# Value projection moved from the shared ps_misc bank to ps_scores[1] for units 2 and up, with a half-major value layout and re-placed waits

A Trainium2 kernel in raw Bass, reviewed for correctness before it was run.

## The reference

~~~python
import numpy as np
import jax
import jax.numpy as jnp
def _softmax(x, axis=-1):
    return jax.nn.softmax(x, axis=axis)
def _gelu(x):
    return jax.nn.gelu(x, approximate=True)
def _silu(x):
    return jax.nn.silu(x)
def _sigmoid(x):
    return jax.nn.sigmoid(x)
def _layernorm(x, axis=-1, eps=1e-05):
    m = jnp.mean(x, axis=axis, keepdims=True)
    v = jnp.var(x, axis=axis, keepdims=True)
    return (x - m) / jnp.sqrt(v + eps)
def _scatter_add(tgt, idx, src, axis=0):
    return tgt.at[idx].add(src)
def _segment_sum(src, seg, n):
    return jax.ops.segment_sum(src, seg, n)
kernel_name = 'mk_conv_seq_d2_conv_nchw128_r2_a7c1d2'
def setup_inputs(seed: int=0):
    np.random.seed(seed)
    _w = jnp.asarray
    def _rec_inputs():
        import jax
        import jax.numpy as jnp
        _gk = jax.random.key(seed)
        x = -0.0005207 + 1.001 * jax.random.normal(jax.random.fold_in(_gk, 1), (4, 64, 32, 32), jnp.float32)
        return x
    x = _rec_inputs()
    def _L0_conv_setup():
        import jax, jax.numpy as jnp
        import numpy as np
        EPS = 1e-05
        GROUPS = 32
        def group_norm(x, w, b):
            B, C, H, W = x.shape
            g = x.reshape(B, GROUPS, C // GROUPS, H, W)
            mean = g.mean(axis=(2, 3, 4), keepdims=True)
            var = g.var(axis=(2, 3, 4), keepdims=True)
            g = (g - mean) * jax.lax.rsqrt(var + EPS)
            g = g.reshape(B, C, H, W)
            return g * w[None, :, None, None] + b[None, :, None, None]
        key = jax.random.key(seed)
        ks = jax.random.split(key, 8)
        B, C, H, W = (4, 64, 32, 32)
        s = 1.0 / np.sqrt(C)
        return {'x': jax.random.normal(ks[0], (B, C, H, W), jnp.float32), 'norm_w': jax.random.normal(ks[1], (C,), jnp.float32), 'norm_b': jax.random.normal(ks[2], (C,), jnp.float32), 'Wq': jax.random.normal(ks[3], (C, C), jnp.float32) * s, 'bq': jnp.zeros((C,), jnp.float32), 'Wk': jax.random.normal(ks[4], (C, C), jnp.float32) * s, 'bk': jnp.zeros((C,), jnp.float32), 'Wv': jax.random.normal(ks[5], (C, C), jnp.float32) * s, 'bv': jnp.zeros((C,), jnp.float32), 'Wo': jax.random.normal(ks[6], (C, C), jnp.float32) * s, 'bo': jnp.zeros((C,), jnp.float32)}
    _L0_conv_all = _L0_conv_setup()
    _L0_conv_in = {k: v for k, v in _L0_conv_all.items() if k in ('norm_w', 'norm_b', 'Wq', 'bq', 'Wk', 'bk', 'Wv', 'bv', 'Wo', 'bo')}
    del _L0_conv_all
    def _L1_conv_setup():
        import jax, jax.numpy as jnp
        import numpy as np
        C = 64
        NUM_GROUPS = 32
        EPS = 1e-06
        def group_norm(x, gamma, beta):
            N, Cc, H, W = x.shape
            xg = x.reshape(N, NUM_GROUPS, -1)
            mean = xg.mean(axis=-1, keepdims=True)
            var = ((xg - mean) ** 2).mean(axis=-1, keepdims=True)
            xn = ((xg - mean) * jax.lax.rsqrt(var + EPS)).reshape(N, Cc, H, W)
            return xn * gamma[None, :, None, None] + beta[None, :, None, None]
        def conv1x1(x, w, b):
            return jnp.einsum('nchw,oc->nohw', x, w) + b[None, :, None, None]
        key = jax.random.key(seed)
        ks = jax.random.split(key, 11)
        s = 1.0 / np.sqrt(C)
        return {'x': jax.random.normal(ks[0], (4, C, 32, 32), dtype=jnp.float32), 'gamma': jnp.ones((C,), jnp.float32), 'beta': jnp.zeros((C,), jnp.float32), 'wq': jax.random.normal(ks[1], (C, C), jnp.float32) * s, 'bq': jnp.zeros((C,), jnp.float32), 'wk': jax.random.normal(ks[2], (C, C), jnp.float32) * s, 'bk': jnp.zeros((C,), jnp.float32), 'wv': jax.random.normal(ks[3], (C, C), jnp.float32) * s, 'bv': jnp.zeros((C,), jnp.float32), 'wo': jax.random.normal(ks[4], (C, C), jnp.float32) * s, 'bo': jnp.zeros((C,), jnp.float32)}
    _L1_conv_all = _L1_conv_setup()
    _L1_conv_in = {k: v for k, v in _L1_conv_all.items() if k in ('gamma', 'beta', 'wq', 'bq', 'wk', 'bk', 'wv', 'bv', 'wo', 'bo')}
    del _L1_conv_all
    return {'x': x, 'L0_conv_norm_w': _L0_conv_in['norm_w'], 'L0_conv_norm_b': _L0_conv_in['norm_b'], 'L0_conv_Wq': _L0_conv_in['Wq'], 'L0_conv_bq': _L0_conv_in['bq'], 'L0_conv_Wk': _L0_conv_in['Wk'], 'L0_conv_bk': _L0_conv_in['bk'], 'L0_conv_Wv': _L0_conv_in['Wv'], 'L0_conv_bv': _L0_conv_in['bv'], 'L0_conv_Wo': _L0_conv_in['Wo'], 'L0_conv_bo': _L0_conv_in['bo'], 'L1_conv_gamma': _L1_conv_in['gamma'], 'L1_conv_beta': _L1_conv_in['beta'], 'L1_conv_wq': _L1_conv_in['wq'], 'L1_conv_bq': _L1_conv_in['bq'], 'L1_conv_wk': _L1_conv_in['wk'], 'L1_conv_bk': _L1_conv_in['bk'], 'L1_conv_wv': _L1_conv_in['wv'], 'L1_conv_bv': _L1_conv_in['bv'], 'L1_conv_wo': _L1_conv_in['wo'], 'L1_conv_bo': _L1_conv_in['bo']}
def reference(x, L0_conv_norm_w, L0_conv_norm_b, L0_conv_Wq, L0_conv_bq, L0_conv_Wk, L0_conv_bk, L0_conv_Wv, L0_conv_bv, L0_conv_Wo, L0_conv_bo, L1_conv_gamma, L1_conv_beta, L1_conv_wq, L1_conv_bq, L1_conv_wk, L1_conv_bk, L1_conv_wv, L1_conv_bv, L1_conv_wo, L1_conv_bo):
    import jax
    import jax.numpy as jnp
    def _L0_conv_ref(x, norm_w, norm_b, Wq, bq, Wk, bk, Wv, bv, Wo, bo):
        import jax, jax.numpy as jnp
        import numpy as np
        EPS = 1e-05
        GROUPS = 32
        def group_norm(x, w, b):
            B, C, H, W = x.shape
            g = x.reshape(B, GROUPS, C // GROUPS, H, W)
            mean = g.mean(axis=(2, 3, 4), keepdims=True)
            var = g.var(axis=(2, 3, 4), keepdims=True)
            g = (g - mean) * jax.lax.rsqrt(var + EPS)
            g = g.reshape(B, C, H, W)
            return g * w[None, :, None, None] + b[None, :, None, None]
        B, C, H, W = x.shape
        h = group_norm(x, norm_w, norm_b)
        h = h.transpose(0, 2, 3, 1)
        q = jnp.einsum('bhwc,cd->bhwd', h, Wq) + bq
        k = jnp.einsum('bhwc,cd->bhwd', h, Wk) + bk
        v = jnp.einsum('bhwc,cd->bhwd', h, Wv) + bv
        N = H * W
        qf = q.reshape(B, N, C)
        kf = k.reshape(B, N, C)
        vf = v.reshape(B, N, C)
        scores = jnp.einsum('bnc,bmc->bnm', qf, kf) * C ** (-0.5)
        attn = jax.nn.softmax(scores, axis=-1)
        o = jnp.einsum('bnm,bmc->bnc', attn, vf)
        o = jnp.einsum('bnc,cd->bnd', o, Wo) + bo
        o = o.reshape(B, H, W, C).transpose(0, 3, 1, 2)
        return x + o
    def _L1_conv_ref(x, gamma, beta, wq, bq, wk, bk, wv, bv, wo, bo):
        import jax, jax.numpy as jnp
        import numpy as np
        C = 64
        NUM_GROUPS = 32
        EPS = 1e-06
        def group_norm(x, gamma, beta):
            N, Cc, H, W = x.shape
            xg = x.reshape(N, NUM_GROUPS, -1)
            mean = xg.mean(axis=-1, keepdims=True)
            var = ((xg - mean) ** 2).mean(axis=-1, keepdims=True)
            xn = ((xg - mean) * jax.lax.rsqrt(var + EPS)).reshape(N, Cc, H, W)
            return xn * gamma[None, :, None, None] + beta[None, :, None, None]
        def conv1x1(x, w, b):
            return jnp.einsum('nchw,oc->nohw', x, w) + b[None, :, None, None]
        N, Cc, H, W = x.shape
        L = H * W
        xn = group_norm(x, gamma, beta)
        q = conv1x1(xn, wq, bq).reshape(N, Cc, L)
        k = conv1x1(xn, wk, bk).reshape(N, Cc, L)
        v = conv1x1(xn, wv, bv).reshape(N, Cc, L)
        scale = 1.0 / jnp.sqrt(jnp.asarray(Cc, x.dtype))
        scores = jnp.einsum('ncl,ncm->nlm', q, k) * scale
        weights = jax.nn.softmax(scores, axis=-1)
        attn = jnp.einsum('nlm,ncm->ncl', weights, v).reshape(N, Cc, H, W)
        return x + conv1x1(attn, wo, bo)
    def _gn(v, G=32, eps=1e-05):
        B_, C_, H_, W_ = v.shape
        g = v.reshape(B_, G, C_ // G, H_, W_)
        m = jnp.mean(g, axis=(2, 3, 4), keepdims=True)
        s = jnp.var(g, axis=(2, 3, 4), keepdims=True)
        return ((g - m) / jnp.sqrt(s + eps)).reshape(v.shape)
    def _ln_c(v, eps=1e-06):
        m = jnp.mean(v, axis=1, keepdims=True)
        s = jnp.var(v, axis=1, keepdims=True)
        return (v - m) / jnp.sqrt(s + eps)
    def _ln_t(v, eps=1e-05):
        m = jnp.mean(v, axis=-1, keepdims=True)
        s = jnp.var(v, axis=-1, keepdims=True)
        return (v - m) / jnp.sqrt(s + eps)
    def _to_tokens(v):
        B_, C_, H_, W_ = v.shape
        return v.reshape(B_, C_, H_ * W_).transpose(0, 2, 1)
    def _from_tokens(t, like):
        B_, C_, H_, W_ = like.shape
        return t.transpose(0, 2, 1).reshape(B_, C_, H_, W_)
    x = _L0_conv_ref(x, L0_conv_norm_w, L0_conv_norm_b, L0_conv_Wq, L0_conv_bq, L0_conv_Wk, L0_conv_bk, L0_conv_Wv, L0_conv_bv, L0_conv_Wo, L0_conv_bo)
    x = _L1_conv_ref(x, L1_conv_gamma, L1_conv_beta, L1_conv_wq, L1_conv_bq, L1_conv_wk, L1_conv_bk, L1_conv_wv, L1_conv_bv, L1_conv_wo, L1_conv_bo)
    return x
_drawn_inputs = setup_inputs
def setup_inputs(seed=0):
    import zlib
    import numpy as np
    out = dict(_drawn_inputs(seed))
    spreads = {'L0_conv_bq': (0.0, 0.389),
     'L0_conv_bk': (0.0, 0.8),
     'L0_conv_bv': (0.0, 0.1),
     'L0_conv_bo': (0.0, 0.1),
     'L1_conv_gamma': (1.0, 0.2),
     'L1_conv_beta': (0.0, 0.1),
     'L1_conv_bq': (0.0, 0.8),
     'L1_conv_bk': (0.0, 0.8),
     'L1_conv_bv': (0.0, 0.1),
     'L1_conv_bo': (0.0, 0.1)}
    factors = {}
    for name, (base, spread) in spreads.items():
        noise = np.random.default_rng([zlib.crc32(name.encode()), seed]).standard_normal(out[name].shape)
        drawn = base * np.exp(spread * noise) if base else spread * noise
        out[name] = jnp.asarray(drawn.astype(out[name].dtype))
    for name, factor in factors.items():
        out[name] = (out[name] * factor).astype(out[name].dtype)
    return out
~~~

## The kernel before

This version passed the check below.

~~~python
from contextlib import ExitStack
import concourse.bass as bass
from concourse import mybir
ALU = mybir.AluOpType
ACT = mybir.ActivationFunctionType
AX = mybir.AxisListType
F32 = mybir.dt.float32
F32R = mybir.dt.float32r
P = 128
C = P // 2
WA = WB = 0
WQ, WK = WA, WA + C
NORM_W, NORM_B, BIAS_QK = P, P + 1, P + 2
VAL_T = P + 3
OUT_W = VAL_T + P
BIAS_O, BIAS_V = OUT_W + P, OUT_W + P + 1
LAYER_COLS = OUT_W + P + 2
EPS = (1e-5, 1e-6)
LAYERS = 2
RING = 3
LEAD = 2
EARLY = 3
CHUNKS = 4
def attention_pair(nc, x, layer_params, consts, out):
    B, _, HALF = x.shape
    N = 2 * HALF
    TILES = N // P
    UNITS = LAYERS * B
    ADDS = TILES - 1
    SCALE = float(C) ** -0.5
    JS = HALF // P
    GN = 7
    STATS = 6
    IN_PLACE = list(range(32))
    PAIRED = [lane ^ 1 for lane in IN_PLACE]
    with ExitStack() as ctx:
        def sb(name, shape, dt=F32):
            return ctx.enter_context(nc.sbuf_tensor(name, shape, dt))
        def psum(name, shape):
            return ctx.enter_context(nc.psum_tensor(name, shape, F32))
        def sem(name):
            return ctx.enter_context(nc.semaphore(name))
        xs = sb("xs", [P, (LAYERS + 1) * B * HALF])
        layer = [sb(f"layer{n}", [P, LAYER_COLS]) for n in range(LAYERS)]
        wvo = [sb(f"wvo{n}", [P, P]) for n in range(LAYERS)]
        out_const = [sb(f"out_const{n}", [P, 1]) for n in range(LAYERS)]
        bias_q = [sb(f"bias_q{n}", [P, 1]) for n in range(LAYERS)]
        bias_k = [sb(f"bias_k{n}", [P, 1]) for n in range(LAYERS)]
        ident = sb("ident", [P, P])
        ones = sb("ones", [P, C])
        ones_r = sb("ones_r", [P, P], F32R)
        minus_half = sb("minus_half", [P, 1])
        stats = sb("stats", [P, 4 * STATS])
        group = sb("group", [P, 2])
        neg_mean = sb("neg_mean", [P, 1])
        var_eps = sb("var_eps", [P, 1])
        rstd = sb("rstd", [P, 1])
        gain = sb("gain", [P, 1])
        shift = sb("shift", [P, 1])
        h = sb("h", [P, HALF])
        q_hi = [sb(f"q_hi{b}", [P, HALF], F32R) for b in range(RING)]
        q_lo = [sb(f"q_lo{b}", [P, HALF], F32R) for b in range(RING)]
        keys = [sb(f"keys{b}", [P, 2 * N], F32R) for b in range(RING)]
        q_row = [sb(f"q_row{b}", [P, HALF], F32R) for b in range(2)]
        vals = [sb(f"vals{b}", [P, HALF]) for b in range(RING)]
        neg_part = [sb(f"neg_part{b}", [P, 2 * TILES]) for b in range(2)]
        neg_max = [sb(f"neg_max{b}", [P, TILES]) for b in range(2)]
        max_rows = sb("max_rows", [TILES, P], F32R)
        probs = [sb(f"probs{t}", [P, N]) for t in range(TILES)]
        prob_sum = [sb(f"prob_sum{b}", [P, N]) for b in range(2)]
        attn = [sb(f"attn{b}", [P, HALF]) for b in range(2)]
        den = sb("den", [P, HALF])
        rden = sb("rden", [P, HALF])
        ps_scores = [psum(f"ps_scores{b}", [P, N]) for b in range(2)]
        ps_max = psum("ps_max", [P, N])
        ps_attn = psum("ps_attn", [P, HALF])
        ps_misc = psum("ps_misc", [P, HALF])
        x_in = [sem(f"x_in{b}") for b in range(B)]
        params_in = [sem(f"params_in{n}") for n in range(LAYERS)]
        consts_in = sem("consts_in")
        ones_set = sem("ones_set")
        half_set = sem("half_set")
        ones_r_set = sem("ones_r_set")
        wvo_zero = sem("wvo_zero")
        rows_zero = sem("rows_zero")
        biases_set = sem("biases_set")
        setup_mm = sem("setup_mm")
        setup_done = sem("setup_done")
        gn_step = sem("gn_step")
        var_ready = sem("var_ready")
        rstd_ready = sem("rstd_ready")
        h_ready = sem("h_ready")
        proj_mm = sem("proj_mm")
        q_hi_done = sem("q_hi_done")
        k_hi_done = sem("k_hi_done")
        q_lo_done = sem("q_lo_done")
        k_lo_done = sem("k_lo_done")
        v_mm = sem("v_mm")
        v_copied = sem("v_copied")
        x_biased = sem("x_biased")
        full_done = sem("full_done")
        k_hi_swapped = [sem(f"k_hi_swapped{b}") for b in range(RING)]
        k_lo_swapped = [sem(f"k_lo_swapped{b}") for b in range(RING)]
        max_mm = sem("max_mm")
        max_done = sem("max_done")
        max_ready = sem("max_ready")
        max_turned = sem("max_turned")
        max_staged = sem("max_staged")
        row_in = [sem(f"row_in{b}") for b in range(2)]
        scores_mm = sem("scores_mm")
        exp_done = sem("exp_done")
        pv_mm = sem("pv_mm")
        added = sem("added")
        late_added = sem("late_added")
        den_mm = sem("den_mm")
        den_copied = sem("den_copied")
        attn_copied = sem("attn_copied")
        rden_done = sem("rden_done")
        normed = sem("normed")
        final_done = sem("final_done")
        last_normed = sem("last_normed")
        last_final = sem("last_final")
        stored = sem("stored")
        full_q, full_k = attn
        LAST = UNITS - 1
        LATE = prob_sum[(LAST + 1) % 2]
        def slot(unit):
            return slice(unit * HALF, (unit + 1) * HALF)
        def chunk(c):
            return slice(c * HALF // CHUNKS, (c + 1) * HALF // CHUNKS)
        def last_half(part):
            at = (LAST + B) * HALF + part * HALF // 2
            return slice(at, at + HALF // 2)
        def halves():
            return (slice(0, HALF), slice(HALF, N))
        def last_swap(unit):
            return 32 * (unit // RING + 1)
        def last_row(unit):
            return 16 * (unit // 2 + 1)
        block = ctx.enter_context(nc.Block())
        @block.sync
        def _(sp):
            for b in range(B):
                sp.dma_start(xs[:, slot(b)], x[b]).then_inc(x_in[b], 16)
            def swap_k_hi(u):
                t = keys[u % RING]
                sp.wait_ge(k_hi_done, u + 1)
                sp.dma_start(t[0:C, N:N + HALF].bitcast(F32), t[C:P, 0:HALF].bitcast(F32)).then_inc(k_hi_swapped[u % RING], 16)
                sp.dma_start(t[C:P, N:N + HALF].bitcast(F32), t[0:C, 0:HALF].bitcast(F32)).then_inc(k_hi_swapped[u % RING], 16)
            def swap_k_lo(u):
                t = keys[u % RING]
                sp.wait_ge(k_lo_done, u + 1)
                sp.dma_start(t[0:C, N + HALF:2 * N].bitcast(F32), t[C:P, HALF:N].bitcast(F32)).then_inc(k_lo_swapped[u % RING], 16)
                sp.dma_start(t[C:P, N + HALF:2 * N].bitcast(F32), t[0:C, HALF:N].bitcast(F32)).then_inc(k_lo_swapped[u % RING], 16)
            def place_rows(u):
                sp.wait_ge(max_staged, u + 1)
                if u < 2:
                    sp.wait_ge(rows_zero, u + 1)
                rows = q_row[u % 2][0:P:C, :].bitcast(F32).rearrange("p (t n) -> p t n", t=JS)
                sp.dma_start(rows, max_rows[:, :].bitcast(F32)).then_inc(row_in[u % 2], 16)
            def store(image):
                unit = UNITS - B + image
                sp.wait_ge(final_done, unit + 1)
                sp.dma_start(out[image], xs[:, slot(unit + B)]).then_inc(stored, 16)
            swap_k_hi(0)
            swap_k_lo(0)
            swap_k_hi(1)
            place_rows(0)
            swap_k_lo(1)
            for w in range(UNITS):
                if w + 2 < UNITS:
                    swap_k_hi(w + 2)
                    swap_k_lo(w + 2)
                if w + 1 < UNITS:
                    place_rows(w + 1)
                if w > B:
                    store(w - 1 - B)
            sp.wait_ge(last_final, 1)
            sp.dma_start(out[B - 1, :, 0:HALF // 2], xs[:, last_half(0)]).then_inc(stored, 16)
            sp.wait_ge(stored, 16 * (B + 1))
        @block.gpsimd
        def _(pool):
            pool.memset(ones[:, :], 1.0).then_inc(ones_set, 1)
            pool.memset(minus_half[:, :], -0.5).then_inc(half_set, 1)
            for n in range(LAYERS):
                pool.memset(wvo[n][:, :], 0.0).then_inc(wvo_zero, 1)
            pool.memset(ones_r[:, :].bitcast(F32), 1.0).then_inc(ones_r_set, 1)
            def root(u):
                pool.wait_ge(var_ready, u + 1)
                pool.tensor_tensor(rstd[:, :], var_eps[:, :], minus_half[:, :], ALU.pow).then_inc(rstd_ready, 1)
            def add(u, t):
                pool.wait_ge(exp_done, TILES * u + t + 1)
                if t == 1:
                    if u >= 2:
                        pool.wait_ge(den_mm, u - 1)
                    first = probs[0]
                else:
                    pool.wait_ge(added, ADDS * u + t - 1)
                    first = prob_sum[u % 2]
                pool.tensor_tensor(prob_sum[u % 2][:, :], first[:, :], probs[t][:, :], ALU.add).then_inc(added, 1)
            def finish(u):
                pool.wait_ge(rden_done, CHUNKS * (u + 1))
                pool.wait_ge(attn_copied, u + 1)
                a = attn[u % 2]
                pool.tensor_tensor(a[:, :], a[:, :], rden[:, :], ALU.mult).then_inc(normed, 1)
                pool.wait_ge(normed, u + 1)
                pool.wait_ge(x_biased, u + 1)
                pool.tensor_tensor(xs[:, slot(u + B)], a[:, :], xs[:, slot(u)], ALU.add).then_inc(final_done, 1)
            def lows(u):
                pool.wait_ge(q_hi_done, u + 1)
                pool.wait_ge(full_done, 2 * u + 1)
                pool.tensor_tensor(q_lo[u][:, :], full_q[:, :], q_hi[u][:, :].bitcast(F32),
                                   ALU.subtract).then_inc(q_lo_done, 1)
                pool.wait_ge(k_hi_done, u + 1)
                pool.wait_ge(full_done, 2 * u + 2)
                pool.tensor_tensor(keys[u][:, HALF:N], full_k[:, :], keys[u][:, 0:HALF].bitcast(F32),
                                   ALU.subtract).then_inc(k_lo_done, 1)
            pool.wait_ge(half_set, 1)
            root(0)
            for b in range(2):
                pool.memset(q_row[b][:, :].bitcast(F32), 0.0).then_inc(rows_zero, 1)
            root(1)
            lows(0)
            lows(1)
            root(2)
            for w in range(UNITS):
                for t in range(1, TILES if w < LAST else EARLY):
                    if t == 4 and 0 < w < LAST - 1:
                        finish(w - 1)
                    if t == TILES - 1 and w + 3 < UNITS:
                        root(w + 3)
                    add(w, t)
        @block.scalar
        def _(act):
            for n in range(LAYERS):
                act.dma_start(layer[n][:, :], layer_params[n]).then_inc(params_in[n], 16)
            act.dma_start(ident[:, :], consts[:, 0:P]).then_inc(consts_in, 16)
            def spread_biases(n):
                act.wait_ge(params_in[n], 16)
                for rows in (slice(0, C), slice(C, P)):
                    act.activation(bias_q[n][rows, :], layer[n][0:C, BIAS_QK:BIAS_QK + 1], ACT.Copy)
                    mm = act.activation(bias_k[n][rows, :], layer[n][C:P, BIAS_QK:BIAS_QK + 1], ACT.Copy)
                mm.then_inc(biases_set, 1)
            def apply_norm(u):
                act.wait_ge(gn_step, GN * u + 7)
                if u:
                    act.wait_ge(v_mm, u)
                act.activation(h[:, :], xs[:, slot(u)], ACT.Identity, bias=shift[:, :],
                               scale=gain[:, :]).then_inc(h_ready, 1)
            def high_q(u):
                act.wait_ge(biases_set, u // B + 1)
                act.wait_ge(proj_mm, u + 1)
                act.activation(q_hi[u % RING][:, 0:HALF], ps_scores[0][:, 0:HALF], ACT.Identity,
                               bias=bias_q[u // B][:, :]).then_inc(q_hi_done, 1)
            def high_k(u):
                act.activation(keys[u % RING][:, 0:HALF], ps_scores[0][:, HALF:N], ACT.Identity,
                               bias=bias_k[u // B][:, :]).then_inc(k_hi_done, 1)
            def copy_v(u):
                act.wait_ge(v_mm, u + 1)
                act.activation(vals[u % RING][:, :], ps_misc[:, :], ACT.Copy).then_inc(v_copied, 1)
            def bias_x(u):
                act.wait_ge(setup_done, u // B + 1)
                act.wait_ge(h_ready, u + 1)
                act.activation(xs[:, slot(u)], xs[:, slot(u)], ACT.Identity,
                               bias=out_const[u // B][:, :]).then_inc(x_biased, 1)
            def stage_max(u):
                if u:
                    act.wait_ge(row_in[(u - 1) % 2], last_row(u - 1))
                act.wait_ge(max_turned, u + 1)
                act.activation(max_rows[:, :], ps_misc[0:TILES, 0:P], ACT.Copy).then_inc(max_staged, 1)
            def exp(u, t):
                act.wait_ge(scores_mm, TILES * u + t + 1)
                if u:
                    act.wait_ge(pv_mm, TILES * (u - 1) + t + 1)
                    act.wait_ge(added, ADDS * (u - 1) + max(t, 1))
                act.activation(probs[t][:, :], ps_scores[t % 2][:, :], ACT.Exp, scale=SCALE).then_inc(exp_done, 1)
            def copy_den(u):
                act.wait_ge(den_mm, u + 1)
                if u:
                    act.wait_ge(rden_done, CHUNKS * u)
                act.activation(den[:, :], ps_misc[:, :], ACT.Copy).then_inc(den_copied, 1)
            def copy_attn(u):
                act.wait_ge(pv_mm, TILES * (u + 1))
                if u >= 2:
                    act.wait_ge(normed, u - 1)
                else:
                    act.wait_ge(k_lo_done, 2)
                act.activation(attn[u % 2][:, :], ps_attn[:, :], ACT.Copy).then_inc(attn_copied, 1)
            def full(u):
                act.wait_ge(q_hi_done, u + 1)
                if u:
                    act.wait_ge(q_lo_done, u)
                act.activation(full_q[:, :], ps_scores[0][:, 0:HALF], ACT.Identity,
                               bias=bias_q[u // B][:, :]).then_inc(full_done, 1)
                if u:
                    act.wait_ge(k_lo_done, u)
                act.activation(full_k[:, :], ps_scores[0][:, HALF:N], ACT.Identity,
                               bias=bias_k[u // B][:, :]).then_inc(full_done, 1)
            def setup(n):
                act.wait_ge(setup_mm, n + 1)
                act.wait_ge(wvo_zero, n + 1)
                for half in range(2):
                    rows = slice(half * C, half * C + C)
                    act.activation(wvo[n][rows, half * C:half * C + C], ps_attn[rows, 0:C], ACT.Copy)
                act.activation(out_const[n][:, :], ps_attn[:, C:C + 1], ACT.Identity,
                               bias=layer[n][:, BIAS_O:BIAS_O + 1]).then_inc(setup_done, 1)
            def affine(u):
                p = layer[u // B]
                act.wait_ge(rstd_ready, u + 1)
                act.activation(gain[:, :], rstd[:, :], ACT.Copy,
                               scale=p[:, NORM_W:NORM_W + 1]).then_inc(gn_step, 1)
                act.wait_ge(gn_step, GN * u + 6)
                act.activation(shift[:, :], neg_mean[:, :], ACT.Identity, scale=gain[:, :],
                               bias=p[:, NORM_B:NORM_B + 1]).then_inc(gn_step, 1)
            spread_biases(0)
            setup(0)
            apply_norm(0)
            act.wait_ge(proj_mm, 1)
            high_k(0)
            full(0)
            affine(1)
            apply_norm(1)
            copy_v(0)
            high_q(1)
            high_k(1)
            full(1)
            copy_v(1)
            bias_x(0)
            bias_x(1)
            spread_biases(1)
            stage_max(0)
            setup(1)
            for w in range(UNITS):
                prep = w + 2 < UNITS
                exp(w, 0)
                exp(w, 1)
                if w:
                    copy_attn(w - 1)
                    copy_den(w - 1)
                if prep:
                    apply_norm(w + 2)
                exp(w, 2)
                exp(w, 3)
                if prep:
                    high_q(w + 2)
                    high_k(w + 2)
                    copy_v(w + 2)
                exp(w, 4)
                exp(w, 5)
                if prep:
                    bias_x(w + 2)
                if w + 1 < UNITS:
                    stage_max(w + 1)
                exp(w, 6)
                exp(w, 7)
            copy_attn(LAST)
            act.wait_ge(last_final, 2)
            act.dma_start(out[B - 1, :, HALF // 2:HALF], xs[:, last_half(1)]).then_inc(stored, 16)
        @block.vector
        def _(dve):
            def gn_group(u):
                base = GN * u
                if u:
                    dve.wait_ge(gn_step, base)
                    dve.wait_ge(rstd_ready, u)
                dve.bn_stats(stats[:, 0:STATS], xs[:, slot(u)]).then_inc(gn_step, 1)
                dve.wait_ge(gn_step, base + 1)
                dve.stream_shuffle(stats[:, STATS:2 * STATS], stats[:, 0:STATS], PAIRED).then_inc(gn_step, 1)
                dve.wait_ge(gn_step, base + 2)
                dve.stream_shuffle(stats[0:C, 2 * STATS:4 * STATS], stats[C:P, 0:2 * STATS], IN_PLACE)
                dve.stream_shuffle(stats[C:P, 2 * STATS:4 * STATS], stats[0:C, 0:2 * STATS], IN_PLACE).then_inc(gn_step, 1)
                dve.wait_ge(gn_step, base + 3)
                dve.bn_aggr(group[:, :], stats[:, :]).then_inc(gn_step, 1)
                dve.wait_ge(gn_step, base + 4)
                dve.tensor_scalar(var_eps[:, :], group[:, 1:2], EPS[u // B], None, ALU.add).then_inc(var_ready, 1)
                dve.tensor_scalar(neg_mean[:, :], group[:, 0:1], -1.0, None, ALU.mult).then_inc(gn_step, 1)
            def gn_affine(u):
                base = GN * u
                p = layer[u // B]
                dve.wait_ge(rstd_ready, u + 1)
                if u:
                    dve.wait_ge(h_ready, u)
                dve.tensor_scalar(gain[:, :], rstd[:, :], p[:, NORM_W:NORM_W + 1], None, ALU.mult).then_inc(gn_step, 1)
                dve.wait_ge(gn_step, base + 6)
                dve.tensor_scalar(shift[:, :], neg_mean[:, :], gain[:, :], p[:, NORM_B:NORM_B + 1],
                                  ALU.mult, ALU.add).then_inc(gn_step, 1)
            def low_q(u):
                dve.wait_ge(q_hi_done, u + 1)
                dve.scalar_tensor_tensor(out=q_lo[u % RING][:, :], in0=ps_scores[0][:, 0:HALF],
                                         scalar=bias_q[u // B][:, :],
                                         in1=q_hi[u % RING][:, 0:HALF].bitcast(F32),
                                         op0=ALU.add, op1=ALU.subtract).then_inc(q_lo_done, 1)
            def low_k(u):
                dve.wait_ge(k_hi_done, u + 1)
                dve.scalar_tensor_tensor(out=keys[u % RING][:, HALF:N], in0=ps_scores[0][:, HALF:N],
                                         scalar=bias_k[u // B][:, :],
                                         in1=keys[u % RING][:, 0:HALF].bitcast(F32),
                                         op0=ALU.add, op1=ALU.subtract).then_inc(k_lo_done, 1)
            def row_max(u, t, ps=ps_max):
                block_, j = divmod(t, JS)
                at = block_ * TILES + j
                dve.wait_ge(max_mm, TILES * u + t + 1)
                dve.tensor_reduce(neg_part[u % 2][:, at:at + JS + 1:JS],
                                  ps[:, :].rearrange("p (h n) -> p h n", h=2), AX.X, ALU.max,
                                  negate=True).then_inc(max_done, 1)
                if t == TILES - 1:
                    dve.wait_ge(max_done, TILES * (u + 1))
                    if u >= 2:
                        dve.wait_ge(max_turned, u - 1)
                    dve.tensor_reduce(neg_max[u % 2][:, :],
                                      neg_part[u % 2][:, :].rearrange("p (b t) -> p t b", b=2), AX.X,
                                      ALU.min).then_inc(max_ready, 1)
            def reciprocal(u, c):
                if c == 0:
                    dve.wait_ge(den_copied, u + 1)
                    if u:
                        dve.wait_ge(normed, u)
                dve.reciprocal(rden[:, chunk(c)], den[:, chunk(c)]).then_inc(rden_done, 1)
            def finish(u):
                a = attn[u % 2]
                dve.wait_ge(attn_copied, u + 1)
                dve.wait_ge(rden_done, CHUNKS * (u + 1))
                dve.tensor_tensor(a[:, :], a[:, :], rden[:, :], ALU.mult).then_inc(normed, 1)
                dve.wait_ge(normed, u + 1)
                dve.wait_ge(x_biased, u + 1)
                dve.tensor_tensor(xs[:, slot(u + B)], a[:, :], xs[:, slot(u)], ALU.add).then_inc(final_done, 1)
            def add_late(t):
                dve.wait_ge(exp_done, TILES * LAST + t + 1)
                if t == EARLY + 1:
                    dve.wait_ge(den_mm, LAST)
                    first = probs[EARLY]
                else:
                    dve.wait_ge(late_added, t - EARLY - 1)
                    first = LATE
                dve.tensor_tensor(LATE[:, :], first[:, :], probs[t][:, :], ALU.add).then_inc(late_added, 1)
            dve.wait_ge(x_in[0], 16)
            gn_group(0)
            dve.wait_ge(params_in[0], 16)
            gn_affine(0)
            dve.wait_ge(x_in[1], 16)
            gn_group(1)
            dve.wait_ge(biases_set, 1)
            dve.wait_ge(proj_mm, 1)
            dve.tensor_scalar(q_hi[0][:, :], ps_scores[0][:, 0:HALF], bias_q[0][:, :], None,
                              ALU.add).then_inc(q_hi_done, 1)
            for t in range(TILES):
                row_max(0, t, (ps_max, ps_scores[1])[t % 2])
            row_max(1, 0, ps_max)
            row_max(1, 1, ps_scores[1])
            dve.wait_ge(x_in[2], 16)
            gn_group(2)
            for b in range(3, B):
                dve.wait_ge(x_in[b], 16)
            for w in range(UNITS):
                prep = w + 2 < UNITS
                nxt = w + 1 < UNITS
                if nxt:
                    row_max(w + 1, 2)
                if prep and not w:
                    gn_affine(w + 2)
                if nxt:
                    row_max(w + 1, 3)
                if prep and w:
                    gn_affine(w + 2)
                if nxt:
                    row_max(w + 1, 4)
                if w and prep:
                    reciprocal(w - 1, 0)
                if nxt:
                    row_max(w + 1, 5)
                if w and not prep:
                    reciprocal(w - 1, 0)
                if w:
                    reciprocal(w - 1, 1)
                if prep:
                    low_q(w + 2)
                    low_k(w + 2)
                elif nxt:
                    row_max(w + 1, 6)
                if w:
                    reciprocal(w - 1, 2)
                    reciprocal(w - 1, 3)
                if prep:
                    row_max(w + 1, 6)
                if nxt:
                    row_max(w + 1, 7)
                if w >= LAST - 1:
                    finish(w - 1)
                if prep:
                    row_max(w + 2, 0)
                    row_max(w + 2, 1)
                if w + 3 < UNITS:
                    if w + 3 >= B:
                        dve.wait_ge(final_done, w + 3 - B + 1)
                    gn_group(w + 3)
                if w == LAST:
                    for t in range(EARLY + 1, TILES - 1):
                        add_late(t)
            a = attn[LAST % 2]
            dve.wait_ge(normed, LAST)
            dve.wait_ge(den_mm, UNITS)
            for c in range(CHUNKS):
                dve.reciprocal(rden[:, chunk(c)], ps_misc[:, chunk(c)]).then_inc(rden_done, 1)
            dve.wait_ge(attn_copied, UNITS)
            dve.wait_ge(x_biased, UNITS)
            dve.wait_ge(rden_done, CHUNKS * UNITS)
            for part in range(2):
                cols = slice(part * HALF // 2, (part + 1) * HALF // 2)
                dve.tensor_tensor(a[:, cols], a[:, cols], rden[:, cols], ALU.mult).then_inc(last_normed, 1)
                dve.wait_ge(last_normed, part + 1)
                dve.tensor_tensor(xs[:, last_half(part)], a[:, cols],
                                  xs[:, LAST * HALF + cols.start:LAST * HALF + cols.stop],
                                  ALU.add).then_inc(last_final, 1)
        @block.tensor
        def _(pe):
            def keep_warm(times, ps=ps_scores[1]):
                for _ in range(times):
                    pe.matmul(ps[0:C, 0:C], ones[:, :], ones[:, :], start=True, stop=True)
            def project(u):
                p = layer[u // B]
                pe.wait_ge(h_ready, u + 1)
                first, second = slice(0, C), slice(C, P)
                q, k = ps_scores[0][:, 0:HALF], ps_scores[0][:, HALF:N]
                pe.matmul(q[first, :], p[first, WQ:WQ + C], h[first, :], start=True, stop=True)
                pe.matmul(q[second, :], p[second, WQ:WQ + C], h[second, :], start=True, stop=True)
                pe.matmul(k[second, :], p[first, WK:WK + C], h[first, :], start=True, stop=True)
                pe.matmul(k[first, :], p[second, WK:WK + C], h[second, :], start=True, stop=True).then_inc(proj_mm, 1)
            def project_v(u):
                for j in range(JS):
                    cols = slice(j * P, (j + 1) * P)
                    mm = pe.matmul(ps_misc[:, cols], h[:, cols], wvo[u // B][:, :], start=True, stop=True)
                mm.then_inc(v_mm, 1)
            def max_scores(u, t, ps=ps_max):
                block_, j = divmod(t, JS)
                q, k = q_hi[u % RING], keys[u % RING]
                if t == 0:
                    pe.wait_ge(q_hi_done, u + 1)
                    pe.wait_ge(k_hi_done, u + 1)
                elif t == JS:
                    pe.wait_ge(k_hi_swapped[u % RING], last_swap(u))
                mine, cols = slice(j * P, (j + 1) * P), slice(block_ * N, block_ * N + HALF)
                pe.matmul(ps[:, 0:HALF], q[0:C, mine], k[0:C, cols], start=True, stop=True)
                pe.matmul(ps[:, HALF:N], q[C:P, mine], k[C:P, cols], start=True, stop=True).then_inc(max_mm, 1)
            def turn_max(u):
                pe.wait_ge(max_ready, u + 1)
                pe.transpose(ps_misc[0:TILES, 0:P], neg_max[u % 2][:, :], ident[:, :]).then_inc(max_turned, 1)
            def scores(u, t):
                q, ql, k, row = q_hi[u % RING], q_lo[u % RING], keys[u % RING], q_row[u % 2]
                if t == 0:
                    pe.wait_ge(k_lo_swapped[u % RING], last_swap(u))
                    pe.wait_ge(q_lo_done, u + 1)
                g = TILES * u + t
                if g >= 2:
                    pe.wait_ge(exp_done, g - 1)
                ps = ps_scores[t % 2]
                n, j = divmod(t, JS)
                a, b = (1 - n) * N + j * P, n * N + j * P
                top, low = slice(0, C), slice(C, P)
                left, right = ps[:, 0:HALF], ps[:, HALF:N]
                pe.matmul(left, k[top, a:a + P], q[top, 0:HALF], start=True, stop=False)
                pe.matmul(right, k[low, b:b + P], q[low, 0:HALF], start=True, stop=False)
                pe.matmul(left, k[top, a:a + P], ql[top, :], start=False, stop=False)
                pe.matmul(right, k[low, b:b + P], ql[low, :], start=False, stop=False)
                pe.matmul(left, k[top, a + HALF:a + HALF + P], q[top, 0:HALF], start=False, stop=False)
                pe.matmul(right, k[low, b + HALF:b + HALF + P], q[low, 0:HALF], start=False, stop=False)
                if t == 0:
                    pe.wait_ge(row_in[u % 2], last_row(u))
                pe.matmul(left, ones_r[top, :], row[top, :], start=False, stop=True)
                pe.matmul(right, ones_r[low, :], row[low, :], start=False, stop=True).then_inc(scores_mm, 1)
            def values(u, t):
                if t == 0:
                    pe.wait_ge(v_copied, u + 1)
                    if u:
                        pe.wait_ge(attn_copied, u)
                pe.wait_ge(exp_done, TILES * u + t + 1)
                n, j = divmod(t, JS)
                v = vals[u % RING][:, j * P + n * C:j * P + n * C + C]
                for half, cols in enumerate(halves()):
                    mm = pe.matmul(ps_attn[half * C:(half + 1) * C, :], v, probs[t][:, cols],
                                   start=(t == 0), stop=(t == TILES - 1))
                mm.then_inc(pv_mm, 1)
            def denominators(u):
                pe.wait_ge(added, ADDS * (u + 1))
                for half, cols in enumerate(halves()):
                    mm = pe.matmul(ps_misc[half * C:(half + 1) * C, :], ones[:, :], prob_sum[u % 2][:, cols],
                                   start=True, stop=True)
                mm.then_inc(den_mm, 1)
            def denominators_last(part):
                if part == 0:
                    pe.wait_ge(den_copied, LAST)
                    pe.wait_ge(added, ADDS * LAST + EARLY - 1)
                elif part == 1:
                    pe.wait_ge(exp_done, TILES * UNITS)
                else:
                    pe.wait_ge(late_added, TILES - EARLY - 2)
                summed = (prob_sum[LAST % 2], probs[TILES - 1], LATE)[part]
                for half, cols in enumerate(halves()):
                    mm = pe.matmul(ps_misc[half * C:(half + 1) * C, :], ones[:, :], summed[:, cols],
                                   start=(part == 0), stop=(part == 2))
                if part == 2:
                    mm.then_inc(den_mm, 1)
            def setup(n):
                p = layer[n]
                pe.wait_ge(params_in[n], 16)
                if n:
                    pe.wait_ge(setup_done, n)
                pe.matmul(ps_attn[:, 0:C], p[0:C, VAL_T:VAL_T + P], p[0:C, OUT_W:OUT_W + C], start=True, stop=True)
                pe.matmul(ps_attn[:, C:C + 1], p[0:C, OUT_W:OUT_W + P], p[0:C, BIAS_V:BIAS_V + 1],
                          start=True, stop=True).then_inc(setup_mm, 1)
            pe.wait_ge(ones_set, 1)
            keep_warm(20)
            setup(0)
            keep_warm(12)
            project(0)
            keep_warm(5)
            max_scores(0, 0, ps_max)
            max_scores(0, 1, ps_scores[1])
            pe.wait_ge(setup_done, 1)
            project_v(0)
            pe.wait_ge(max_done, 1)
            max_scores(0, 2, ps_max)
            keep_warm(4, ps_attn)
            pe.wait_ge(full_done, 2)
            project(1)
            pe.wait_ge(max_done, 2)
            max_scores(0, 3, ps_scores[1])
            pe.wait_ge(max_done, 3)
            max_scores(0, 4, ps_max)
            pe.wait_ge(v_copied, 1)
            project_v(1)
            for t in range(5, TILES):
                pe.wait_ge(max_done, t - 1)
                max_scores(0, t, (ps_max, ps_scores[1])[t % 2])
                keep_warm(6, ps_attn)
            pe.wait_ge(max_done, TILES - 1)
            max_scores(1, 0, ps_max)
            setup(1)
            pe.wait_ge(consts_in, 16)
            pe.wait_ge(v_copied, 2)
            turn_max(0)
            pe.wait_ge(max_done, TILES)
            max_scores(1, 1, ps_scores[1])
            pe.wait_ge(setup_done, 2)
            keep_warm(12, ps_attn)
            pe.wait_ge(ones_r_set, 1)
            pe.wait_ge(full_done, 4)
            for w in range(UNITS):
                prep = w + 2 < UNITS
                nxt = w + 1 < UNITS
                def next_max(m):
                    if m < TILES and nxt:
                        pe.wait_ge(max_done, TILES * (w + 1) + m)
                        max_scores(w + 1, m)
                    elif m >= TILES and prep:
                        pe.wait_ge(max_done, TILES * (w + 2) + m - TILES)
                        max_scores(w + 2, m - TILES)
                if w:
                    next_max(2)
                scores(w, 0)
                if w == 0:
                    next_max(2)
                scores(w, 1)
                next_max(3)
                if w:
                    values(w - 1, 6)
                    values(w - 1, 7)
                    if prep:
                        pe.wait_ge(max_staged, w + 1)
                        denominators(w - 1)
                next_max(4)
                scores(w, 2)
                scores(w, 3)
                if w and not prep:
                    pe.wait_ge(max_staged, min(w + 1, UNITS))
                    denominators(w - 1)
                next_max(5)
                if prep:
                    pe.wait_ge(exp_done, TILES * w + 3)
                    project(w + 2)
                    if w:
                        pe.wait_ge(den_copied, w)
                    else:
                        pe.wait_ge(max_staged, 1)
                    project_v(w + 2)
                values(w, 0)
                values(w, 1)
                next_max(6)
                if prep:
                    pe.wait_ge(q_lo_done, w + 3)
                    pe.wait_ge(k_lo_done, w + 3)
                scores(w, 4)
                scores(w, 5)
                next_max(7)
                values(w, 2)
                values(w, 3)
                if nxt:
                    if prep:
                        pe.wait_ge(v_copied, w + 3)
                    elif w:
                        pe.wait_ge(den_copied, w)
                    turn_max(w + 1)
                next_max(8)
                scores(w, 6)
                scores(w, 7)
                next_max(9)
                if w < LAST:
                    values(w, 4)
                    values(w, 5)
            denominators_last(0)
            values(LAST, 4)
            denominators_last(1)
            denominators_last(2)
            values(LAST, 5)
            values(LAST, 6)
            values(LAST, 7)
def pack_layer(np, wq, wk, bq, bk, v_rows, o_cols, bv, bo, norm_w, norm_b):
    C = wq.shape[0]
    p = np.zeros((P, LAYER_COLS), wq.dtype)
    for half, at in enumerate((WA, WB)):
        rows = slice(half * C, half * C + C)
        p[rows, at:at + C] = wq
        p[rows, at + C:at + P] = wk
        p[rows, NORM_W] = norm_w
        p[rows, NORM_B] = norm_b
        p[rows, BIAS_QK] = (bq, bk)[half]
        p[rows, BIAS_O] = bo
        p[0:C, VAL_T + half * C:VAL_T + half * C + C] = v_rows
        p[0:C, OUT_W + half * C:OUT_W + half * C + C] = o_cols
    p[0:C, BIAS_V] = bv
    return p
def kernel(**inputs):
    import numpy as np
    import concourse.bacc as bacc
    from concourse.bass_utils import run_bass_kernel_spmd
    a = {k: np.asarray(v) for k, v in inputs.items()}
    x = a["x"]
    B, C, H, W = x.shape
    half = H * W // 2
    xh = np.ascontiguousarray(x.reshape(B, C, 2, half).transpose(0, 2, 1, 3).reshape(B, 2 * C, half))
    g0 = lambda n: a["L0_conv_" + n]
    g1 = lambda n: a["L1_conv_" + n]
    layers = np.stack([
        pack_layer(np, g0("Wq"), g0("Wk"), g0("bq"), g0("bk"), g0("Wv").T, g0("Wo"), g0("bv"), g0("bo"),
                   g0("norm_w"), g0("norm_b")),
        pack_layer(np, g1("wq").T, g1("wk").T, g1("bq"), g1("bk"), g1("wv"), g1("wo").T, g1("bv"), g1("bo"),
                   g1("gamma"), g1("beta")),
    ])
    per_group = C // 32
    group = np.arange(P) % C // per_group
    consts = np.concatenate([np.eye(P), (group[:, None] == group[None, :]) / (4 * per_group)], 1).astype(np.float32)
    nc = bacc.Bacc("TRN2", target_bir_lowering=False, num_devices=1)
    arrays = {"x_dram": xh, "layers_dram": layers, "consts_dram": consts}
    aps = [nc.dram_tensor(k, v.shape, F32, kind="ExternalInput").ap() for k, v in arrays.items()]
    out = nc.dram_tensor("out_dram", xh.shape, F32, kind="ExternalOutput").ap()
    attention_pair(nc, *aps, out)
    r = run_bass_kernel_spmd(nc, [arrays], core_ids=[0])
    got = r.results[0]["out_dram"]
    return got.reshape(B, 2, C, half).transpose(0, 2, 1, 3).reshape(B, C, H, W)
~~~

## The change

For units 2 and up, the value projection is computed as two 64-row matmuls per column block, one per image half, into the two banks of `ps_scores[1]` while that buffer is idle between `scores(w, 3)` and `scores(w, 5)`. This skips the zero blocks of `wvo` and frees `ps_misc`, so the projection no longer queues behind the denominators and the turned maxima. `vals` becomes half-major, `[n][j][c]`, and `values` indexes it that way. Units 0 and 1 still project into `ps_misc`, and `copy_v` permutes them into the new layout.

~~~diff
--- before.py
+++ after.py
@@ -256,9 +256,16 @@
                 act.activation(keys[u % RING][:, 0:HALF], ps_scores[0][:, HALF:N], ACT.Identity,
                                bias=bias_k[u // B][:, :]).then_inc(k_hi_done, 1)
             def copy_v(u):
                 act.wait_ge(v_mm, u + 1)
-                act.activation(vals[u % RING][:, :], ps_misc[:, :], ACT.Copy).then_inc(v_copied, 1)
+                v = vals[u % RING][:, :]
+                if u < 2:
+                    act.activation(v.rearrange("p (n j c) -> p j n c", n=2, j=JS),
+                                   ps_misc[:, :].rearrange("p (j n c) -> p j n c", j=JS, n=2), ACT.Copy).then_inc(v_copied, 1)
+                else:
+                    act.activation(v.rearrange("p (n m) -> p n m", n=2),
+                                   ps_scores[1][:, :].rearrange("p (n m) -> p n m", n=2)[:, :, 0:JS * C],
+                                   ACT.Copy).then_inc(v_copied, 1)
             def bias_x(u):
                 act.wait_ge(setup_done, u // B + 1)
                 act.wait_ge(h_ready, u + 1)
                 act.activation(xs[:, slot(u)], xs[:, slot(u)], ACT.Identity,
@@ -525,11 +532,16 @@
                 pe.matmul(q[second, :], p[second, WQ:WQ + C], h[second, :], start=True, stop=True)
                 pe.matmul(k[second, :], p[first, WK:WK + C], h[first, :], start=True, stop=True)
                 pe.matmul(k[first, :], p[second, WK:WK + C], h[second, :], start=True, stop=True).then_inc(proj_mm, 1)
             def project_v(u):
+                ps, v = ps_scores[1], wvo[u // B]
                 for j in range(JS):
-                    cols = slice(j * P, (j + 1) * P)
-                    mm = pe.matmul(ps_misc[:, cols], h[:, cols], wvo[u // B][:, :], start=True, stop=True)
+                    cols, at = slice(j * P, (j + 1) * P), j * C
+                    if u < 2:
+                        mm = pe.matmul(ps_misc[:, cols], h[:, cols], v[:, :], start=True, stop=True)
+                    else:
+                        pe.matmul(ps[:, at:at + C], h[0:C, cols], v[0:C, 0:C], start=True, stop=True)
+                        mm = pe.matmul(ps[:, HALF + at:HALF + at + C], h[C:P, cols], v[C:P, C:P], start=True, stop=True)
                 mm.then_inc(v_mm, 1)
             def max_scores(u, t, ps=ps_max):
                 block_, j = divmod(t, JS)
                 q, k = q_hi[u % RING], keys[u % RING]
@@ -573,9 +585,9 @@
                     if u:
                         pe.wait_ge(attn_copied, u)
                 pe.wait_ge(exp_done, TILES * u + t + 1)
                 n, j = divmod(t, JS)
-                v = vals[u % RING][:, j * P + n * C:j * P + n * C + C]
+                v = vals[u % RING][:, n * JS * C + j * C:n * JS * C + (j + 1) * C]
                 for half, cols in enumerate(halves()):
                     mm = pe.matmul(ps_attn[half * C:(half + 1) * C, :], v, probs[t][:, cols],
                                    start=(t == 0), stop=(t == TILES - 1))
                 mm.then_inc(pv_mm, 1)
@@ -633,11 +645,11 @@
                 max_scores(0, t, (ps_max, ps_scores[1])[t % 2])
                 keep_warm(6, ps_attn)
             pe.wait_ge(max_done, TILES - 1)
             max_scores(1, 0, ps_max)
+            pe.wait_ge(v_copied, 2)
             setup(1)
             pe.wait_ge(consts_in, 16)
-            pe.wait_ge(v_copied, 2)
             turn_max(0)
             pe.wait_ge(max_done, TILES)
             max_scores(1, 1, ps_scores[1])
             pe.wait_ge(setup_done, 2)
@@ -676,29 +688,28 @@
                 next_max(5)
                 if prep:
                     pe.wait_ge(exp_done, TILES * w + 3)
                     project(w + 2)
-                    if w:
-                        pe.wait_ge(den_copied, w)
-                    else:
-                        pe.wait_ge(max_staged, 1)
+                    pe.wait_ge(exp_done, TILES * w + 4)
                     project_v(w + 2)
                 values(w, 0)
                 values(w, 1)
                 next_max(6)
                 if prep:
                     pe.wait_ge(q_lo_done, w + 3)
                     pe.wait_ge(k_lo_done, w + 3)
                 scores(w, 4)
+                if prep:
+                    pe.wait_ge(v_copied, w + 3)
                 scores(w, 5)
                 next_max(7)
                 values(w, 2)
                 values(w, 3)
                 if nxt:
-                    if prep:
-                        pe.wait_ge(v_copied, w + 3)
-                    elif w:
+                    if w:
                         pe.wait_ge(den_copied, w)
+                    else:
+                        pe.wait_ge(max_staged, 1)
                     turn_max(w + 1)
                 next_max(8)
                 scores(w, 6)
                 scores(w, 7)
~~~

## The check

The check is the build for the chip, then a run in the instruction-level simulator with its race detector on. The run must end, and the outputs must be finite and agree with the reference within bounds. The ways it can end:

A. it passes
B. a data race: two accesses to the same memory (SBUF, PSUM or DRAM) that nothing orders, a PSUM bank conflict among them
C. a semaphore race: a wait that different increments can meet, or an increment or clear that is not ordered with a wait and can change what the wait sees
D. deadlock or hang: instructions wait on each other for ever, whether the build finds the cycle, the simulator stops, or the run times out
E. NaN or inf turns up in an output or on the way
F. wrong values: finite, but they differ from the reference by more than the check allows
G. a read of memory that was never written or still holds another tile's data, or an access out of bounds
H. the build refuses the kernel: no space, an operand or instruction that the hardware rules do not allow, or a check of the builder such as low-precision accumulation
I. the chip stops the program with an error

## The review, before the run

Sizes: N=1024, HALF=512, TILES=8, JS=4, C=64, UNITS=8. Each `ps_scores` tensor spans two banks; `ps_attn` and `ps_misc` span one each. `prep` holds for w=0..5, so the new path serves units 2..7.

**`ps_scores[1]` handoff (riskiest).**
- The previous user is `scores(w, 3)`, read by `exp(w, 3)`. That exp raises `exp_done` to 8w+4, which is exactly the new `pe.wait_ge(exp_done, TILES * w + 4)`. The existing wait for 8w+3 covers only `exp(w, 2)` on `ps_scores[0]`.
- `copy_v(w+2)` waits for `v_mm` at w+3, raised by the last of the eight matmuls.
- The next writer, `scores(w, 5)`, comes after `pe.wait_ge(v_copied, w + 3)`. `scores(w, 4)` uses `ps_scores[0]` and does not need that wait.
- VectorE reads `ps_scores[1]` only in the prologue, last in `row_max(1, 1, ps_scores[1])`. `next_max(2)` at w=0 waits for `max_done` 10 before `scores(0, 1)`, which closes that.

**Banks and row tiles.** The rows-0 matmul writes columns `at`, in bank 0. The rows-64 matmul writes `HALF + at`, in bank 1. The Trainium skill's PSUM page forbids different row tiles in one bank at once. Here they always differ, as in `scores` and `max_scores`. Every matmul is its own `start`/`stop` group and no group is open in these banks, so clearing the bits harms nothing. The old code also wrote four `start=True` slices into one bank.

**`ps_misc`.**
- Prologue: `project_v(0)`, `v_copied` 1, `project_v(1)`, `v_copied` 2, `turn_max(0)`. The moved wait is still ahead of `turn_max(0)`.
- w=0: `turn_max(1)` now waits for `max_staged` 1, which is the read by `stage_max(0)`.
- w≥1: `denominators(w-1)` waits for `max_staged` w+1, and `turn_max(w+1)` waits for `den_copied` w. This also holds at w=6, where there is no prep.
- The final denominators are untouched.

**Deadlock.**
- ScalarE order is `exp(w,2)`, `exp(w,3)`, `high_q`, `high_k`, `copy_v`, `exp(w,4)`. `exp(w,3)` needs `scores(w,3)` and earlier-unit work, all issued before PE's new wait.
- `copy_v` needs only `project` and `project_v`, both issued before the wait in front of `scores(w,5)`.
- Moving `v_copied` 2 ahead of `setup(1)` is safe. `copy_v(1)` precedes `stage_max(0)` and `setup(1)` on ScalarE and needs neither.

**Layout.**
- New path: PSUM column n·512 + j·64 + c is copied through `[:, :, 0:JS * C]` to `vals` column n·256 + j·64 + c.
- Units 0 and 1: `(j n c)` is permuted to `(n j c)`; both operands are [128,4,2,64].
- `values` reads `n * JS * C + j * C`, the same mapping. Every column read was written, and all 512 columns of `vals` are filled.

**Operands.** `h[C:P, cols]` and `v[C:P, C:P]` both start at partition 64. The two diagonal blocks are the ones `setup` fills. M=128 and N=64 fit, and three free dimensions on the activation are ordinary.

**Buffer reuse.**
- `vals[(w+2)%3]` was last read by `values(w-1, 7)`, which precedes `project_v(w+2)` on PE. The `v_mm` wait orders the copy after it.
- `h` is rewritten only after `v_mm`.
- `wvo[1]` is covered by the prologue's `setup_done` 2.

**Numerics.** Only zero products are dropped; everything stays fp32.

The place deserving least trust is the `ps_scores[1]` interval between `exp(w, 3)` and `scores(w, 5)`. Both ends carry an exact wait.

A 91%, B 3%, C 1%, D 2%, E 0.5%, F 1%, G 0.5%, H 1%, I 0%.

Forecast: A.

## The result

The version passed the check. It also gave the right result on a Trainium2 chip.

## An earlier try

An earlier version of this change failed with a data race:

~~~text
PsumBankConflict: PSUM bank conflict (core 0): Activation READ(ps_pair) and the earlier PE WRITE(ps_pair) both use PSUM bank 6, partitions 0-31, and nothing orders them: the earlier instruction is PE instruction #61 and engine Activation is only synchronized with PE instructions through #55. Two engines may not access one 2048-byte PSUM bank within the same 32-partition quadrant at the same time, reads included and whether or not their bytes overlap (here partitions 0-63 on PE and 0-127 on Activation): the bank is one single-ported RAM per partition and the hardware does not arbitrate. On trn2 the NEFF runs to completion and NRT reports TRAINIUM_NC_ERROR_TYPE_PSUM_COLLISION (NRT_EXEC_COMPLETED_WITH_ERR, code 1004), a colliding read can return corrupted data and a colliding Activation or DVE write is mostly dropped; measured for every pairing of a PE write, an Activation read or write and a DVE read or write in one block, clean across quadrants and across banks. Order the two with a semaphore wait, or put them on different banks. (neuron-cc's scheduler fences such pairs, in a pass concourse does not run; Tile serializes the accesses to each PSUM bank.)
[cut]
~~~

From that version to this one:

~~~diff
--- before.py
+++ after.py
@@ -73,8 +73,8 @@
         rden = sb("rden", [P, HALF])
         ps_scores = [psum(f"ps_scores{b}", [P, N]) for b in range(2)]
         ps_max = psum("ps_max", [P, N])
-        ps_pair = psum("ps_pair", [P, N])
-        ps_attn, ps_misc = ps_pair[:, 0:HALF], ps_pair[:, HALF:N]
+        ps_attn = psum("ps_attn", [P, HALF])
+        ps_misc = psum("ps_misc", [P, HALF])
         x_in = [sem(f"x_in{b}") for b in range(B)]
         params_in = [sem(f"params_in{n}") for n in range(LAYERS)]
         consts_in = sem("consts_in")
@@ -257,9 +257,14 @@
                                bias=bias_k[u // B][:, :]).then_inc(k_hi_done, 1)
             def copy_v(u):
                 act.wait_ge(v_mm, u + 1)
-                ps = (ps_scores[1] if u >= 2 else ps_pair)[:, :].rearrange("p (h n) -> p h n", h=2)
-                act.activation(vals[u % RING][:, :].rearrange("p (h n) -> p h n", h=2), ps[:, :, 0:JS * C],
-                               ACT.Copy).then_inc(v_copied, 1)
+                v = vals[u % RING][:, :]
+                if u < 2:
+                    act.activation(v.rearrange("p (n j c) -> p j n c", n=2, j=JS),
+                                   ps_misc[:, :].rearrange("p (j n c) -> p j n c", j=JS, n=2), ACT.Copy).then_inc(v_copied, 1)
+                else:
+                    act.activation(v.rearrange("p (n m) -> p n m", n=2),
+                                   ps_scores[1][:, :].rearrange("p (n m) -> p n m", n=2)[:, :, 0:JS * C],
+                                   ACT.Copy).then_inc(v_copied, 1)
             def bias_x(u):
                 act.wait_ge(setup_done, u // B + 1)
                 act.wait_ge(h_ready, u + 1)
@@ -528,11 +533,14 @@
                 pe.matmul(k[second, :], p[first, WK:WK + C], h[first, :], start=True, stop=True)
                 pe.matmul(k[first, :], p[second, WK:WK + C], h[second, :], start=True, stop=True).then_inc(proj_mm, 1)
             def project_v(u):
-                ps, v = ps_scores[1] if u >= 2 else ps_pair, wvo[u // B]
+                ps, v = ps_scores[1], wvo[u // B]
                 for j in range(JS):
                     cols, at = slice(j * P, (j + 1) * P), j * C
-                    pe.matmul(ps[:, at:at + C], h[0:C, cols], v[0:C, 0:C], start=True, stop=True)
-                    mm = pe.matmul(ps[:, HALF + at:HALF + at + C], h[C:P, cols], v[C:P, C:P], start=True, stop=True)
+                    if u < 2:
+                        mm = pe.matmul(ps_misc[:, cols], h[:, cols], v[:, :], start=True, stop=True)
+                    else:
+                        pe.matmul(ps[:, at:at + C], h[0:C, cols], v[0:C, 0:C], start=True, stop=True)
+                        mm = pe.matmul(ps[:, HALF + at:HALF + at + C], h[C:P, cols], v[C:P, C:P], start=True, stop=True)
                 mm.then_inc(v_mm, 1)
             def max_scores(u, t, ps=ps_max):
                 block_, j = divmod(t, JS)
@@ -623,7 +631,7 @@
             project_v(0)
             pe.wait_ge(max_done, 1)
             max_scores(0, 2, ps_max)
-            keep_warm(4, ps_attn[:, HALF - C:HALF])
+            keep_warm(4, ps_attn)
             pe.wait_ge(full_done, 2)
             project(1)
             pe.wait_ge(max_done, 2)
@@ -635,7 +643,7 @@
             for t in range(5, TILES):
                 pe.wait_ge(max_done, t - 1)
                 max_scores(0, t, (ps_max, ps_scores[1])[t % 2])
-                keep_warm(6, ps_attn[:, HALF - C:HALF])
+                keep_warm(6, ps_attn)
             pe.wait_ge(max_done, TILES - 1)
             max_scores(1, 0, ps_max)
             pe.wait_ge(v_copied, 2)
~~~

## Which parts matter

Each of these was run through the same check:

- the change without its part at lines 260 to 260 (from `act.activation(vals[u % RING][:, :], ps_misc[:, :], ACT.Copy).then_inc`) of the kernel before: gave wrong values ("output 0 (4, 64, 32, 32): relative error 2.538e+01 (under 2e-2 is asked for); farthest at (3, 51, 8, 18): 154.40383911132812 for 0.20971179008483887")
- the change without its part at lines 529 to 531 (from `for j in range(JS):`) of the kernel before: gave wrong values ("output 0 (4, 64, 32, 32): relative error 4.334e+01 (under 2e-2 is asked for); farthest at (2, 30, 21, 6): -140.10614013671875 for 1.0797100067138672")
- the change without its part at lines 680 to 683 (from `if w:`) of the kernel before: failed with a data race ("PsumBankConflict: PSUM bank conflict (core 0): Activation READ(ps_scores1) and the earlier PE WRITE(ps_scores1) both use PSUM bank 2, partitions 0-31, and nothing orders them: the earlier instruction is PE instruction #161 and engine Activation is only synchronized with PE instructions through #150. Two engines may not access one 2048-byte PSUM bank within the same 32-partition quadrant at the same time, reads included and whether or not their bytes overlap (here partitions 0-127 on PE and 0-127 on Activation): the bank is one single-ported RAM per parti")

## Why

The version passed the check and gave the right result on a Trainium2 chip. The main question is the time `ps_scores[1]` spends holding values.

**Opening the interval.** `pe.wait_ge(exp_done, TILES * w + 4)` stands before `project_v(w + 2)`. The count 8w+4 is raised by `exp(w, 3)`, the last reader of `scores(w, 3)` in that buffer. The count 8w+3 reaches only as far as `exp(w, 2)`, which reads `ps_scores[0]`.

The run that restored the old waits there (lines 680 to 683) failed with a bank conflict. Counting only matmuls and transposes from 1, the prologue issues 112. Trip w=0 adds `scores(0,0)` to 120, `next_max` to 122, `scores(0,1)` to 130, two `next_max` to 134, `scores(0,2)` to 142 and `scores(0,3)` to 150.

After that, `next_max(5)` ends at 152 and `project(2)` at 156. The message's #161 is therefore the fifth matmul of `project_v(2)`. ScalarE, synchronized through #150, is in `exp(0, 3)`.

**Closing it.** `copy_v(w+2)` waits for `v_mm`. Then `pe.wait_ge(v_copied, w + 3)` stands ahead of `scores(w, 5)`. Inside `scores(w, 5)` the wait is only `exp_done` 8w+4, and `copy_v` follows `exp(w, 3)` on ScalarE, so that count says nothing of the copy. By reading, this wait is needed; its removal was not run.

**Prologue.** The earlier try also put units 0 and 1 into both halves of `ps_pair`, while `keep_warm` wrote other columns of the `ps_attn` half. By the same count with eight matmuls in `project_v(0)`, #55 is its last matmul, #56 and #57 are `max_scores(0, 2)`, and #61 is the last of `keep_warm(4, ...)`.

So `copy_v(0)` read a bank that `keep_warm` wrote, with nothing to order the two. The columns were disjoint, which does not help. The message's partitions 0-63 fit `ps[0:C, 0:C]`.

Here units 0 and 1 go to `ps_misc` alone, and `keep_warm(4, ps_attn)` hits another bank. `project_v(1)` and `turn_max(0)` each stand behind a `v_copied` wait. The move of `v_copied` 2 above `setup(1)` was already in the earlier try, where `setup(1)` wrote the shared pair. With separate banks its old place would also have protected `turn_max(0)`; not run.

**`ps_misc` in the main loop.** `turn_max(w + 1)` waits for `den_copied` w, or for `max_staged` 1 at w=0. By reading, `exp_done` 8w+4 already implies both, since `copy_den(w-1)` and `stage_max(0)` come before `exp(w, 3)` on ScalarE. The run that kept the old `project_v` still wrote `ps_misc` there without the old `den_copied` w or `max_staged` 1 wait, behind `h_ready` w+3 (in `project`) and `exp_done` 8w+4, both raised after those reads on ScalarE, and it failed on values, not on a race.

**Layout.** PSUM column n·512 + j·64 + c goes to `vals` column n·256 + j·64 + c, which `values` reads as `n * JS * C + j * C`. The `u < 2` branch permutes the old order into the same one. Two runs show that the producer and the copy must move together:
- With the old `copy_v`, the relative error was 2.538e+01. Later units copy `ps_misc`, and units 0 and 1 keep the old order.
- With the old `project_v`, it was 4.334e+01. Later units copy leftover scores from `ps_scores[1]`.

How much each cause contributes to the first error is not settled. Leaving out the `v_copied` wait, the `turn_max` waits or the new `values` index was not run.

## On a chip

This version did give the right result on a Trainium2 chip, so the simulator's pass is borne out for the run made. What one such run leaves open is timing: by the Trainium skill's PSUM page a colliding read near the edge of the overlap can return wrong data without the error being raised, so safety rests on the waits in the code rather than on the clean run.

## The review in hindsight

The forecast of A was right. The deciding step was to name the last reader of `ps_scores[1]` and match it to a number: "That exp raises `exp_done` to 8w+4, which is exactly the new `pe.wait_ge(exp_done, TILES * w + 4)`." The run without that part failed at that spot, between `project_v(2)` and `exp(0, 3)`.

The review was also right to test the far end separately, with `v_copied` w+3 ahead of `scores(w, 5)`, and to map the columns through both branches of `copy_v`. The two wrong-value runs confirm that the producer and the copy go together; that `values` belongs with them follows by reading.

One gap is real though harmless here. The prologue check lists `project_v`, `v_copied` and `turn_max` but never sets `keep_warm`, which writes `ps_attn` around `copy_v(0)` and `copy_v(1)`, beside those reads. It is closed by `ps_attn` and `ps_misc` being separate one-bank tensors, and this is where the earlier try failed. The review also lists the `turn_max` waits as guards without noticing that `exp_done` 8w+4 already covers them.

## What to carry to other kernels

When a matmul output moves into a PSUM buffer borrowed from another stage, find the last reader before the loan and the first writer after it, and match each to a semaphore count; a count one short may cover only the other buffer of the pair. Judge conflicts by bank and quadrant, and include filler matmuls: disjoint columns of one bank did not save the earlier try. When a layout changes, move the producer, the copy and every reader together, since leaving out the producer's or the copy's part gave finite but badly wrong values.
